# A change to a kernel

A Trainium2 kernel in raw Bass. Each change is traced through the code before it is run; then its result is given, and at the end why.

## The inputs

From the reference program:

~~~python
kernel_name = 'mk_decoder_preln_d1_seqx_r2_029c3d'
~~~

The reference program's inputs, by name, type and shape:

~~~text
x: float32 [4, 1024, 512]
ctx_1024: float32 [4, 1024, 512]
L0_attn_Wqkv: float32 [512, 1536]
L0_attn_bqkv: float32 [1536]
L0_attn_Wout: float32 [512, 512]
L0_attn_bout: float32 [512]
L0_xattn_wq: float32 [512, 512]
L0_xattn_bq: float32 [512]
L0_xattn_wk: float32 [512, 512]
L0_xattn_bk: float32 [512]
L0_xattn_wv: float32 [512, 512]
L0_xattn_bv: float32 [512]
L0_xattn_wo: float32 [512, 512]
L0_xattn_bo: float32 [512]
L0_xattn_pos_bias: float32 [1024, 1024]
L0_xattn_gamma: float32 [512]
L0_xattn_beta: float32 [512]
L0_xattn_w1: float32 [512, 2048]
L0_xattn_b1: float32 [2048]
L0_xattn_w2: float32 [2048, 512]
L0_xattn_b2: float32 [512]
L0_ffn_w1: float32 [2048, 512]
L0_ffn_conv_w: float32 [2048, 1, 3]
L0_ffn_conv_b: float32 [2048]
L0_ffn_w2: float32 [512, 2048]
~~~

## The kernel

This version passes the check below. Parts that the changes do not touch are left out, as marked.

~~~python
import math
from contextlib import ExitStack
import concourse.bass as bass
from concourse import mybir
F32 = mybir.dt.float32
F32R = mybir.dt.float32r
BF16 = mybir.dt.bfloat16
I32 = mybir.dt.int32
ALU = mybir.AluOpType
ACT = mybir.ActivationFunctionType
AX = mybir.AxisListType
P = 128
B, T, D = 4, 1024, 512
HEADS, DH = 16, 32
HID = 2048
N = B * T
KB = D // P
TB = T // P
HALF = 512
# ... lines 20 to 26 stand in the diff
        return ctx.enter_context(nc.psum_tensor(f"{stage}_{name}", shape, dt))
    semaphores = []
# ... lines 29 to 35 stand in the diff
    return sb, ps, sem
def past(engine, sem, value):
    if not (isinstance(value, int) and value <= 0):
        engine.wait_ge(sem, value)
def half_of(rows, n):
    return rows.rearrange("(n t p) d -> n p t d", p=P, t=HT)[bass.ds(n, 1)].rearrange("a p t d -> p (a t) d")
def tile_of(rows, i):
    return rows.rearrange("(n p) d -> n p d", p=P)[bass.ds(i, 1)].rearrange("a p d -> p (a d)")
# ... lines 44 to 61 left out
    for _ in range(4):
# ... lines 63 to 67 left out
def project_qkv(nc, x, Wqkv, bqkv, ffn_w1, ffn_w2, qk_parts, v_rows, w1T_parts, w2T_parts, w_mean):
# ... lines 69 to 79 left out
    with ExitStack() as ctx:
        sb, ps, sem = memory(nc, ctx, "qkv")
# ... lines 82 to 90 left out
        w_raw = sb("w_raw", [P, KB, W3])
        w_hi = sb("w_hi", [P, KB, W3], F32R)
        w_lo = sb("w_lo", [P, KB, W3], F32R)
# ... lines 94 to 97 left out
        x_in = sb("x_in", [P, 2, HT, D])
# ... lines 99 to 123 left out
        w_loaded = [sem(f"w_loaded{c}") for c in range(KB)]
        bias_loaded = sem("bias_loaded")
        bias_ready = sem("bias_ready")
        w_hi_ready = sem("w_hi_ready")
        w_lo_ready = [sem(f"w_lo_ready{c}") for c in range(KB)]
        ident_step = sem("ident_step")
        x_loaded = [sem(f"x_loaded{h}") for h in range(2)]
# ... lines 131 to 150 left out
        with nc.Block() as block:
            @block.sync
            def _(sp):
                sp.dma_start(x_in[:, 0], x_half[0]).then_inc(x_loaded[0], 16)
                for c in range(KB):
                    sp.dma_start(w_raw[:, c], w_rows[:, c]).then_inc(w_loaded[c], 16)
                sp.dma_start(x_in[:, 1], x_half[1]).then_inc(x_loaded[1], 16)
                def pair(b, last):
                    for h in range(2):
                        n = b * 2 + h
                        if not last:
                            sp.wait_ge(norm_ready, (n + 1) * HT)
                            sp.dma_start(x_in[:, h], x_half[bass.ds(n + 2, 1)].rearrange("a p t d -> p (a t) d"))\
                              .then_inc(x_loaded[h], 16)
# ... lines 165 to 183 left out
            def _(pool):
# ... lines 185 to 189 left out
                for c in (1, 3):
                    pool.wait_ge(w_hi_ready, c + 1)
                    pool.tensor_tensor(w_lo[:, c], w_raw[:, c], w_hi[:, c].bitcast(F32), ALU.subtract).then_inc(w_lo_ready[c], 1)
# ... lines 193 to 234 left out
            def _(pe):
# ... lines 236 to 259 left out
                def products(n, h, weights):
                    for f in range(PER_HALF):
# ... lines 262 to 267 left out
                        for c in range(KB):
                            if f == 0:
                                pe.wait_ge(w_lo_ready[c], 1)
# ... lines 271 to 295 left out
            def _(act):
# ... lines 297 to 335 left out
                def round_w(c):
                    act.wait_ge(w_loaded[c], 16)
                    act.copy(w_hi[:, c], w_raw[:, c]).then_inc(w_hi_ready, 1)
# ... lines 339 to 349 left out
            def _(dve):
                dve.sem_inc(acc_read, ACC)
                dve.sem_inc(xlo_ready, 2)
                def normalise(n, h):
                    s0 = n * STEPS
                    for t in range(HT):
                        dve.bn_stats(stats[:, h, t], x_in[:, h, t]).then_inc(stat_step, 1)
# ... lines 357 to 362 left out
                    for t in range(HT):
                        dve.tensor_scalar(normed[:, h, t], x_in[:, h, t], moments[:, h, t, 0:1],
                                          rstd[:, h, t:t + 1], ALU.subtract, ALU.mult).then_inc(norm_ready, 1)
                def split_x(n, h):
                    for c in range(KB):
# ... lines 368 to 370 left out
                        dve.tensor_tensor(xT_lo[:, h, c], turned[:, c % 2], xT_hi[:, h, c].bitcast(F32),
                                          ALU.subtract).then_inc(xlo_ready, 1)
# ... lines 373 to 398 left out
                def pair(b, last, weights):
                    for h in range(2):
# ... lines 401 to 404 left out
                        for f in range(PER_HALF):
# ... lines 406 to 410 left out
                            if f == (LATE if late else 1) and not last:
                                dve.wait_ge(turned_ready, (n + 1) * KB)
                                dve.wait_ge(x_loaded[h], (b + 2) * 16)
                                normalise(n + 2, h)
                def split_w(c):
                    dve.wait_ge(w_hi_ready, c + 1)
                    dve.tensor_tensor(w_lo[:, c], w_raw[:, c], w_hi[:, c].bitcast(F32), ALU.subtract).then_inc(w_lo_ready[c], 1)
                dve.wait_ge(x_loaded[0], 16)
# ... lines 419 to 424 left out
                dve.wait_ge(x_loaded[1], 16)
                normalise(1, 1)
                pair(0, False, False)
                mean_weights()
# ... lines 429 to 435 stand in the diff
    G = T // QG
    NG = HEADS // GH
    SLOPE = 2.0 ** -(2.0 ** -(math.log2(HEADS) - 3))
    PER_GROUP = GH * JT
    UNITS = G * PER_GROUP
# ... lines 441 to 445 left out
    with ExitStack() as ctx:
        sb, ps, sem = memory(nc, ctx, "attend")
# ... lines 448 to 487 left out
        rdenT_ready = sem("rdenT_ready")
        out_ready = sem("out_ready")
# ... lines 490 to 495 stand in the diff
        o_dram = o_parts.rearrange("b g p s t -> (b g) p s t")
        def split(i):
# ... lines 498 to 500 left out
        def exists(turn, group, back):
            return not (isinstance(turn, int) and turn * G + group < back)
# ... lines 503 to 507 left out
        def final(turn):
            return isinstance(turn, int) and turn == TURNS - 1
        with nc.Block() as block:
            @block.sync
            def _(sp):
                def body(turn):
                    first = isinstance(turn, int) and turn == 0
                    for h in range(GH):
                        if not first:
                            sp.wait_ge(scores_ready, turn * UNITS - PER_GROUP + JT * (h + 1))
                        rows = slice(h * DH, (h + 1) * DH)
                        for stack, dram, order in ((k_stack, k_dram, (0, 0, 1)), (q_stack, q_dram, (0, 1, 0))):
                            for r, s in enumerate(order):
                                sp.dma_start(stack[r * DH:(r + 1) * DH, h].bitcast(F32),
                                             dram[bass.ds(turn, 1), rows, s].rearrange("a p t -> p (a t)"))\
                                  .then_inc(qk_loaded[h], 16)
                    for c in range(TB):
                        if not first:
# ... lines 526 to 534 stand in the diff
                identity(pool, ident[:, :], ident_step)
                pool.wait_ge(setup_step, HEADS)
                for b in range(1, B):
# ... lines 538 to 540 left out
                def tables(turn):
                    first = isinstance(turn, int) and turn == 0
                    if not first:
# ... lines 544 to 547 left out
                    for h in range(GH):
                        if not first:
# ... lines 550 to 553 left out
                                           ALU.mult).then_inc(table_ready, 1)
                def low_part(turn, qg):
                    group = turn * G + qg - 2
# ... lines 557 to 564 stand in the diff
                turns(pool, body)
                low_part(TURNS, 0)
                low_part(TURNS, 1)
            @block.tensor
            def _(pe):
                pe.wait_ge(ident_step, 2)
                def score(turn, i):
# ... lines 572 to 575 left out
                    if not (isinstance(u, int) and u < 2):
                        pe.wait_ge(probs_ready, u - 1)
                    queries = slice(qg * QG + j * P, qg * QG + (j + 1) * P)
                    for k in range(T // HALF):
                        last = pe.matmul(scores[:, i % 2, k * HALF:(k + 1) * HALF], q_stack[:, h, queries],
                                         k_stack[:, h, k * HALF:(k + 1) * HALF], start=True, stop=True)
                    last.then_inc(scores_ready, 1)
                def turn_probs(turn, i):
                    u = turn * UNITS + i
                    pe.wait_ge(probs_ready, u + 1)
                    for x in range(2):
                        if not (isinstance(u, int) and u == 0):
# ... lines 588 to 592 left out
                def times_v(turn, qg, c):
# ... lines 594 to 601 left out
                    for h in range(GH):
                        rows = slice(h * DH, (h + 1) * DH)
# ... lines 604 to 634 left out
            def _(act):
                def exp(turn, i):
# ... lines 637 to 641 left out
                    if i % PER_GROUP == 0 and exists(turn, qg, 2):
                        act.wait_ge(rden_ready, turn * G + qg - 1)
                    act.activation(probs[:, i % 2], scores[:, i % 2], ACT.Exp, bias=neg_max[:, i % 4:i % 4 + 1],
                                   scale=-1.0, accum_out=den[:, qg % 2, j, h:h + 1]).then_inc(probs_ready, 1)
                def copy(turn, i, x):
                    qg, h, j = split(i)
                    act.wait_ge(turned_ready[x], turn * UNITS + i + 1)
                    if i % PER_GROUP == 0 and exists(turn, qg, 2):
                        act.wait_ge(pv_step, (turn * G + qg - 1) * TB)
                    act.copy(probsT[:, qg % 2, x * HB:(x + 1) * HB, h, j * P:(j + 1) * P], turned[:, x]).then_inc(copied[x], 1)
                def round_out(turn, qg):
                    group = turn * G + qg - 2
                    act.wait_ge(out_ready, group + 1)
                    if not (isinstance(group, int) and group == 0):
                        act.wait_ge(out_stored, group * 16)
                    act.copy(out_parts[:, 0], out_full[:, :]).then_inc(out_hi_ready, 1)
                def store_out(turn, qg):
# ... lines 659 to 661 left out
                    act.dma_start(o_dram[bass.ds(to, 1), :, :, tg * QG:(tg + 1) * QG].rearrange("a p s t -> p (a s) t"),
                                  out_parts[:, :, :].bitcast(F32)).then_inc(out_stored, 16)
                def copy_den(turn, qg):
                    act.wait_ge(den_turned_ready, turn * G + qg)
# ... lines 666 to 691 left out
                act.wait_ge(out_stored, TURNS * G * 16)
            @block.vector
            def _(dve):
# ... lines 695 to 707 left out
                def copy(turn, i):
                    qg, h, j = split(i)
                    dve.wait_ge(turned_ready[1], turn * UNITS + i + 1)
                    if i % PER_GROUP == 0 and exists(turn, qg, 2):
                        dve.wait_ge(pv_step, (turn * G + qg - 1) * TB)
                    dve.tensor_copy(probsT[:, qg % 2, HB:TB, h, j * P:(j + 1) * P], turned[:, 1]).then_inc(copied[1], 1)
                def before(turn, i):
                    qg, k = i // PER_GROUP, i % PER_GROUP
                    if k == 0 and exists(turn, qg, 2):
                        group = turn * G + qg - 2
                        dve.wait_ge(rdenT_ready, group + 1)
                        if not (isinstance(group, int) and group == 0):
# ... lines 720 to 722 left out
                    if k == 1 and exists(turn, qg, 1):
                        group = turn * G + qg - 1
                        dve.wait_ge(probs_ready, (group + 1) * PER_GROUP)
                        if not (isinstance(group, int) and group == 0):
# ... lines 727 to 731 left out
                def body(turn):
                    for i in range(UNITS):
                        if not (final(turn) and i + 1 >= UNITS):
                            maximum(*shifted(turn, i, 1))
                        if not (isinstance(turn, int) and turn == 0 and i == 0):
# ... lines 737 to 739 left out
                        before(turn, i)
                maximum(0, 0)
                turns(dve, body)
# ... lines 743 to 749 stand in the diff
    GROUP = 32
    STACK = 3 * GROUP
    assert NH == TB
# ... lines 753 to 769 stand in the diff
        emb_bo = sb("emb_bo", [P, 2, D])
        stats = sb("stats", [P, HT, 6])
        moments = sb("moments", [P, HT, 2])
# ... lines 773 to 775 left out
        eT_hi = sb("eT_hi", [P, KB, HALF], F32R)
        eT_lo = sb("eT_lo", [P, KB, HALF], F32R)
# ... lines 778 to 787 left out
        w_raw = kT[:, :, :].rearrange("p (i a) (b n) -> p i (a b) n", i=2, n=D)
# ... lines 789 to 792 left out
        turned = ps("turned", [P, 2, HALF])
        acc = ps("acc", [P, HT, HALF])
        band_turned = ps("band_turned", [P, HALF])
        w_loaded = [sem(f"w_loaded{i}") for i in range(2)]
        biases_loaded = sem("biases_loaded")
        w_hi_ready, w_lo_ready = sem("w_hi_ready"), sem("w_lo_ready")
        ident_step = sem("ident_step")
        o_loaded, x_loaded, ctx_loaded = sem("o_loaded"), sem("x_loaded"), sem("ctx_loaded")
        x_biased = sem("x_biased")
        out_ready, k_ready, v_ready, q_ready = (sem(f"{m}_ready") for m in NAMES)
        out_read, k_read, v_read, q_read = (sem(f"{m}_read") for m in NAMES)
# ... lines 804 to 840 left out
        with nc.Block() as block:
            @block.sync
            def _(sp):
                def load(n, b, h):
                    past(sp, out_ready, n * HT)
                    for g in range(KB):
                        sp.dma_start(o_in[:, g].bitcast(F32), o_parts[bass.ds(b, 1), g, :, :, h * HALF:(h + 1) * HALF]
                                     .rearrange("a p s t -> p (a s) t")).then_inc(o_loaded, 16)
                    past(sp, out_read, n * HT)
                    sp.dma_start(x_in[:, :, :], half_of(x, n)).then_inc(x_loaded, 16)
                def load_ctx(n):
                    past(sp, emb_ready, n * HT)
                    sp.dma_start(ctx_in[:, :, :], half_of(ctx_rows, n)).then_inc(ctx_loaded, 16)
                def store(n):
                    sp.wait_ge(norm_ready, (n + 1) * HT)
                    sp.dma_start(half_of(x1_rows, n), x1[:, :, :]).then_inc(x1_stored, 16)
                    for t in range(HT):
                        sp.wait_ge(bo_added, n * HT + t + 1)
                        sp.dma_start(tile_of(emb_rows, n * HT + t), emb_bo[:, t % 2]).then_inc(emb_stored[t % 2], 16)
                def load_band(t):
                    past(sp, band_turned_ready, t - 1)
                    near, cols = near_columns(t)
                    sp.dma_start(band[:, t % 2, cols], pos_bias[t * P:(t + 1) * P, near[0] * P:(near[-1] + 1) * P])\
                      .then_inc(band_loaded[t % 2], 16)
                def store_band(t):
                    sp.wait_ge(ew_lo_ready, 2 * (t + 1))
# ... lines 867 to 878 stand in the diff
                load_ctx(1)
                def step(n, h, more, b):
                    if more == 2:
                        load(n + 2, b + 1, h)
# ... lines 883 to 890 left out
                    if h == 1:
                        for tile, cols, ready, stored in ((kT, ek_cols, ek_ready, ek_stored), (vT, ekv_cols, ekv_ready, ekv_stored)):
# ... lines 893 to 896 left out
                        sp.dma_start(sum_cols[bass.ds(b, 1)].rearrange("a i c p t -> p (a i c) t"),
# ... lines 898 to 901 left out
                sp.dma_start(e0_rows, e0_stack[:, :].bitcast(F32)).then_inc(e0_stored, 16)
# ... lines 903 to 913 left out
            def _(pool):
                for tile, vector in ((bias_out, bout), (bias_o, bo), (bias_q, bq)):
                    pool.dma_start(tile[:, :], row(vector, 0, D)).then_inc(biases_loaded, 16)
                with nc.allow_non_contiguous_dma(reason="small bias vectors"):
                    for tile, vector in ((bias_k, bk), (bias_v, bv)):
                        pool.dma_start(tile[:, :], columns(vector, 0, D)).then_inc(biases_loaded, 16)
# ... lines 920 to 926 stand in the diff
                    pool.wait_ge(ctx_loaded, (n + 1) * 16)
                    for t in range(HT):
                        i = n * HT + t
# ... lines 930 to 959 left out
            def _(pe):
# ... lines 961 to 965 left out
                def by_rows(hi, lo, m):
                    return [pair for c in range(KB) for pair in
                            ((hi(c), w_hi[m][:, c]), (hi(c), w_lo[m][:, c]), (lo(c), w_hi[m][:, c]))]
                def by_columns(hi, lo, m, cols):
# ... lines 970 to 976 stand in the diff
                        elif not (isinstance(n, int) and n == 0):
                            pe.wait_ge(q_read, (n - 2) * HT + t + 1)
                        toks = slice(t * P, (t + 1) * P)
                        product(acc[:, t], by_rows(lambda c: o_in[:, c, 0, toks], lambda c: o_in[:, c, 1, toks], "out"), out_ready)
# ... lines 981 to 987 left out
                def step(n, h, more, b):
                    if more:
                        out_products(n + 1)
                    hi, lo = lambda c: eT_hi[:, c], lambda c: eT_lo[:, c]
# ... lines 992 to 998 stand in the diff
                        else:
# ... lines 1000 to 1011 stand in the diff
                        product(acc[:, t], by_rows(lambda c: hi(c)[:, toks], lambda c: lo(c)[:, toks], "q"), q_ready)
                    turn_band(n)
                    if more:
                        turn(n + 1, (h + 1) % 2)
                def turn_band(t):
                    pe.wait_ge(far_ready, t + 1)
                    past(pe, ew_lo_ready, 2 * t)
                    for c in range(ADJ):
# ... lines 1020 to 1035 stand in the diff
                    for c in range(KB):
                        act.wait_ge(turned_ready, n * KB + c + 1)
                        act.copy(eT_hi[:, c], turned[:, c % 2]).then_inc(ehi_ready, 1)
                def step(n, h, more, b):
                    for tile, bias, ready, read, stored in ((kT, bias_k, k_ready, k_read, ek_stored),
# ... lines 1041 to 1045 left out
                        for f in range(KB):
                            act.wait_ge(ready, n * KB + f + 1)
                            act.activation(tile[:, f, h * HALF:(h + 1) * HALF], acc[:, f], ACT.Identity,
# ... lines 1049 to 1057 left out
                    for t in range(HT):
# ... lines 1059 to 1063 left out
                        act.dma_start(tile_of(expq_rows, i), expq[:, t % 2]).then_inc(expq_stored[t % 2], 16)
# ... lines 1065 to 1071 left out
                round_w(3, NAMES[3])
                steps(act, step)
            @block.vector
# ... lines 1075 to 1081 stand in the diff
                    s0 = n * STEPS
                    past(dve, x1_stored, n * 16)
                    for t in range(HT):
                        i = n * HT + t
                        dve.wait_ge(x_biased, i + 1)
                        dve.wait_ge(out_ready, i + 1)
                        dve.tensor_tensor(x1[:, t], acc[:, t], x_in[:, t], ALU.add).then_inc(out_read, 1)
                        dve.wait_ge(out_read, i + 1)
                        dve.bn_stats(stats[:, t], x1[:, t]).then_inc(stat_step, 1)
                    dve.wait_ge(stat_step, s0 + HT)
                    dve.sem_inc(wait_taken, 1)
                    for t in range(HT):
                        dve.bn_aggr(moments[:, t], stats[:, t]).then_inc(stat_step, 1)
                    dve.wait_ge(stat_step, s0 + 2 * HT)
                    rsqrt(dve, moments[:, :, 1], rstd[:, :], nt_half[:, :], nt_square[:, :], stat_step, s0 + 2 * HT)
                    past(dve, turned_ready, n * KB)
                    past(dve, bo_added, n * HT)
                    for t in range(HT):
                        dve.tensor_scalar(emb[:, t], x1[:, t], moments[:, t, 0:1], rstd[:, t:t + 1],
                                          ALU.subtract, ALU.mult).then_inc(norm_ready, 1)
# ... lines 1102 to 1108 left out
                def step(n, h, more, b):
# ... lines 1110 to 1136 left out
                    dve.tensor_tensor(ewT_lo[:, n % 2], band_turned[:, 0:ADJ * P], ewT_hi[:, n % 2].bitcast(F32), ALU.subtract)\
                        .then_inc(ew_lo_ready, 1)
                    part = e0_stack[GROUP:2 * GROUP, n * P:(n + 1) * P]
                    dve.tensor_tensor(part, band_turned[GROUP:2 * GROUP, ADJ * P:], part.bitcast(F32), ALU.subtract).then_inc(ew_lo_ready, 1)
                    if h == 1:
                        for f in range(KB):
                            dve.wait_ge(v_read, n * KB + f + 1)
                            dve.wait_ge(ek_ready, b * KB + f + 1)
                            dve.tensor_tensor(vT[:, f], vT[:, f], kT[:, f], ALU.mult).then_inc(ekv_ready, 1)
                        for f in range(KB):
# ... lines 1147 to 1155 stand in the diff
                steps(dve, step)
def mix_out(nc, ewT_parts, e0_rows, wo, gamma, beta, emb_rows, expq_rows, ek_cols, ekv_cols, sum_cols, a_rows):
    ADJ = 3
# ... lines 1159 to 1165 left out
    with ExitStack() as ctx:
        sb, ps, sem = memory(nc, ctx, "mix_out")
# ... lines 1168 to 1174 left out
        w_hi = sb("w_hi", [P, KB, D], F32R)
        w_lo = sb("w_lo", [P, KB, D], F32R)
# ... lines 1177 to 1190 left out
        w_raw = z[:, 0]
# ... lines 1192 to 1206 left out
        w_hi_ready, w_lo_ready = sem("w_hi_ready"), sem("w_lo_ready")
# ... lines 1208 to 1239 left out
        with nc.Block() as block:
            @block.sync
            def _(sp):
                def load_ew(t):
                    near = adjacent(t)
                    cols = slice((near[0] - t + 1) * P, (near[-1] - t + 2) * P)
                    for i, tile in enumerate((ewT_hi, ewT_lo)):
                        sp.dma_start(tile[:, t, cols].bitcast(F32), ewT_parts[t, :, i, cols]).then_inc(ew_loaded[t], 16)
# ... lines 1248 to 1252 left out
                def load_sums(b):
                    past(sp, sums_copied, b * 3)
                    sp.dma_start(sums_in[:, :, :, :].rearrange("p i c t -> p (i c) t"),
                                 sum_cols[bass.ds(b, 1)].rearrange("a i c p t -> p (a i c) t")).then_inc(sums_loaded, 16)
                def load_rows(b, t):
                    past(sp, read["den"], b * TB + t - 3)
                    sp.dma_start(expq_in[:, t % 4], tile_of(expq_rows, b * TB + t)).then_inc(expq_loaded[t % 4], 16)
                    past(sp, read["out"], b * TB + t - 3)
                    sp.dma_start(emb_in[:, t % 4], tile_of(emb_rows, b * TB + t)).then_inc(emb_loaded[t % 4], 16)
# ... lines 1262 to 1273 left out
                sp.dma_start(e0_stack[:, :].bitcast(F32), e0_rows).then_inc(e0_loaded, 16)
# ... lines 1275 to 1278 left out
                sp.dma_start(w_raw, wo.rearrange("(c p) n -> p c n", p=P)).then_inc(loaded, 16)
# ... lines 1280 to 1283 left out
            def _(pool):
# ... lines 1285 to 1296 left out
                def split_e(b, t, i):
# ... lines 1298 to 1300 left out
                    pool.tensor_tensor(e_lo[:, t, i], e_full[:, i], e_hi[:, t, i].bitcast(F32), ALU.subtract).then_inc(e_lo_ready, 1)
                def scale_and_shift(b, h, tiles):
# ... lines 1303 to 1309 left out
                    if HT - 1 in tiles:
                        pool.wait_ge(shifted, (n + 1) * HT)
                        pool.sem_inc(wait_taken, 1)
                        pool.dma_start(half_of(a_rows, n), z[:, h]).then_inc(stored[h], 16)
# ... lines 1314 to 1336 left out
                pool.dma_start(half_of(a_rows, 2 * B - 1), z[:, 1]).then_inc(stored[1], 16)
# ... lines 1338 to 1340 left out
            def _(pe):
# ... lines 1342 to 1390 left out
                def out_product(b, s):
                    t = s - LAG
                    pe.wait_ge(y_lo_ready, b * TB + t + 1)
                    if isinstance(t, int) and isinstance(b, int) and b == 0 and t == 0:
                        pe.wait_ge(w_lo_ready, 1)
# ... lines 1396 to 1425 left out
            def _(act):
# ... lines 1427 to 1442 left out
                def body(b, first, more):
                    for s in range(TB):
# ... lines 1445 to 1450 left out
                        if first and s == 0:
                            act.wait_ge(loaded, 16)
                            act.copy(w_hi[:, :, :], w_raw).then_inc(w_hi_ready, 1)
# ... lines 1454 to 1463 left out
            def _(dve):
                def split_sums(b):
                    for i in range(2):
                        dve.wait_ge(sums_hi, b * 2 + i + 1)
                        part = sums[2 * GROUP:STACK, i]
                        dve.tensor_tensor(part, sum_acc[2 * GROUP:STACK, i], part.bitcast(F32), ALU.subtract).then_inc(sums_split, 1)
                def split_y(b, t):
                    dve.wait_ge(y_hi_ready, b * TB + t + 1)
                    dve.tensor_tensor(yT_lo[:, t % 2], turned[:, 0], yT_hi[:, t % 2].bitcast(F32), ALU.subtract).then_inc(y_lo_ready, 1)
# ... lines 1473 to 1484 left out
                def residual(b, t):
# ... lines 1486 to 1496 left out
                    if k == HT - 1:
# ... lines 1498 to 1505 left out
                        else:
                            for j in range(HT):
                                dve.tensor_scalar(z[:, h, j], z[:, h, j], moments[:, j, 0:1], rstd[:, j:j + 1],
                                                  ALU.subtract, ALU.mult).then_inc(norm_ready, 1)
                def finish_last(h):
                    for j in range(HT):
                        dve.scalar_tensor_tensor(out=z[:, h, j], in0=z[:, h, j], scalar=moments[:, j, 0:1], in1=gamma_row[:, :],
                                                 op0=ALU.subtract, op1=ALU.mult).then_inc(last_scaled, 1)
# ... lines 1514 to 1517 left out
                def body(b, first, more):
                    for s in range(TB):
                        if not (first and s < LAG):
                            split_y(b, s - LAG)
                        if first and s == 1:
                            dve.wait_ge(w_hi_ready, 1)
                            dve.tensor_tensor(w_lo[:, :, :], w_raw, w_hi[:, :, :].bitcast(F32), ALU.subtract).then_inc(w_lo_ready, 1)
# ... lines 1525 to 1536 left out
def cross_ffn(nc, w1, b1, w2, b2, gamma, beta, a_rows, x1_rows, w_mean, x2_rows, xq_parts, x_units):
# ... lines 1538 to 1549 left out
    with ExitStack() as ctx:
        sb, ps, sem = memory(nc, ctx, "cross_ffn")
# ... lines 1552 to 1588 left out
        w_loaded = [sem(f"w_loaded{i}") for i in range(2)]
        rows_loaded = sem("rows_loaded")
        w_hi_ready, w_lo_ready = sem("w_hi_ready"), sem("w_lo_ready")
# ... lines 1592 to 1626 left out
        with nc.Block() as block:
            @block.sync
            def _(sp):
                def load_a(n, h):
                    past(sp, out_read, (n - 1) * HT)
                    sp.dma_start(a_in[:, h], half_of(a_rows, n)).then_inc(a_loaded[h], 16)
                load_a(0, 0)
                for k in range(CHUNKS):
                    past(sp, w_lo_ready, 2 * k - 1)
                    sp.dma_start(w1_raw[:, :, :], w1[:, k * W:(k + 1) * W].rearrange("(c p) n -> p c n", p=P))\
                        .then_inc(w_loaded[0], 16)
                    past(sp, w_lo_ready, 2 * k)
                    sp.dma_start(w2_raw[:, :, :], w2[k * W:(k + 1) * W, :].rearrange("(c p) n -> p c n", p=P))\
                        .then_inc(w_loaded[1], 16)
                def store(n):
                    sp.wait_ge(x2_ready, (n + 1) * HT)
                    sp.dma_start(half_of(x2_rows, n), z[:, :, :]).then_inc(stored, 16)
                def step(n, h, more, b):
                    if more:
                        load_a(n + 1, 1 - h)
                    if isinstance(n, int) and n == 0:
                        sp.wait_ge(w_lo_ready, 2 * CHUNKS)
# ... lines 1649 to 1670 left out
            def _(pool):
# ... lines 1672 to 1688 left out
            def _(pe):
# ... lines 1690 to 1710 left out
                def w2_product(n, j):
                    if isinstance(n, int) and n == 0 and j % (HB // CHUNKS) == 0:
                        pe.wait_ge(w_lo_ready, 2 * (j // (HB // CHUNKS)) + 2)
# ... lines 1714 to 1749 left out
            def _(act):
                def round_w(k):
                    for i, (hi, _, raw) in enumerate(chunk(k)):
                        act.wait_ge(w_loaded[i], (k + 1) * 16)
                        act.copy(hi, raw).then_inc(w_hi_ready, 1)
# ... lines 1755 to 1794 left out
            def _(dve):
                dve.sem_inc(alo_ready, 2)
                dve.wait_ge(rows_loaded, 4 * 16)
                def split_w(k):
                    for i, (hi, lo, raw) in enumerate(chunk(k)):
                        dve.wait_ge(w_hi_ready, 2 * k + i + 1)
                        dve.tensor_tensor(lo, raw, hi.bitcast(F32), ALU.subtract).then_inc(w_lo_ready, 1)
                def split_a(n):
                    for c in range(KB):
                        dve.wait_ge(ahi_ready, n * KB + c + 1)
                        dve.tensor_tensor(aT_lo[:, c], turned[:, c % 2], aT_hi[:, c].bitcast(F32), ALU.subtract).then_inc(alo_ready, 1)
# ... lines 1806 to 1812 left out
                def norm(n):
# ... lines 1814 to 1823 left out
                    for t in range(HT):
                        dve.scalar_tensor_tensor(out=z[:, t], in0=z[:, t], scalar=moments[:, t, 0:1], in1=gamma_row[:, :],
                                                 op0=ALU.subtract, op1=ALU.mult).then_inc(scaled, 1)
# ... lines 1827 to 1843 left out
                def quantise_x(n, t):
# ... lines 1845 to 1847 left out
                    dve.tensor_scalar(xn[:, :], z[:, t], x_moments[:, t, 0:1], x_rstd[:, t:t1], ALU.subtract, ALU.mult).then_inc(x_step, 1)
# ... lines 1849 to 1888 left out
def quantised_ffn(nc, w1T_parts, conv_w, conv_b, w2T_parts, w_mean, x2_rows, xq_parts, x_units, out_rows):
# ... lines 1890 to 1895 left out
    with ExitStack() as ctx:
        sb, ps, sem = memory(nc, ctx, "quantised_ffn")
# ... lines 1898 to 1925 left out
        w_loaded = [sem(f"w_loaded{i}") for i in range(2)]
# ... lines 1927 to 1957 left out
        with nc.Block() as block:
            @block.sync
            def _(sp):
# ... lines 1961 to 1969 left out
                sp.dma_start(w1T[:, :, :], w1T_parts.rearrange("k p n -> p k n")).then_inc(w_loaded[0], 16)
                sp.dma_start(w2T[:, :, :], w2T_parts.rearrange("f p n -> p f n")).then_inc(w_loaded[1], 16)
# ... lines 1972 to 1985 left out
            def _(pool):
# ... lines 1987 to 2017 left out
            def _(pe):
# ... lines 2019 to 2067 left out
                pe.wait_ge(w_loaded[0], 16)
                pe.wait_ge(w_loaded[1], 16)
                sequences(pe, body)
            @block.scalar
            def _(act):
# ... lines 2073 to 2112 left out
            def _(dve):
# ... lines 2114 to 2139 left out
                def dequantise(b, f):
# ... lines 2141 to 2144 left out
                    for s in range(2):
                        dve.wait_ge(h_ready, i * 2 + s + 1)
                        dve.tensor_tensor(y[:, f % 2, 1 + s * HALF:1 + (s + 1) * HALF], big[:, (f % 2) * 2 + s],
                                          unit_row[:, b % 2, s * HALF:(s + 1) * HALF], ALU.mult).then_inc(y_ready, 1)
# ... lines 2149 to 2178 left out
def decoder_layer(nc, x, ctx_1024, attn_Wqkv, attn_bqkv, attn_Wout, attn_bout, wq, bq, wk, bk, wv, bv, wo, bo, pos_bias,
# ... lines 2180 to 2182 left out
    def rows(tensor):
        return tensor.rearrange("b t d -> (b t) d")
    qk_parts = dram("qk_parts", [2, B, KB, P, 2, T])
    v_rows = dram("v_rows", [B, KB, T, P])
    o_parts = dram("o_parts", [B, KB, P, 2, T])
    x1_rows, emb_rows, expq_rows = (dram(name, [N, D]) for name in ("x1_rows", "emb_rows", "expq_rows"))
    ek_cols, ekv_cols = dram("ek_cols", [B, KB, P, T]), dram("ekv_cols", [B, KB, P, T])
    sum_cols = dram("sum_cols", [B, 2, KB, P, TB])
    a_rows, x2_rows = dram("a_rows", [N, D]), dram("x2_rows", [N, D])
    ewT_parts, e0_rows = dram("ewT_parts", [TB, P, 2, 3 * P]), dram("e0_rows", [96, T])
    xq_parts, x_units = dram("xq_parts", [N // P, P, D], BF16), dram("x_units", [N])
    w1T_parts, w2T_parts = dram("w1T_parts", [KB, P, HID], BF16), dram("w2T_parts", [HID // P, P, D], BF16)
# ... lines 2195 to 2203 stand in the diff
INPUTS = ["x", "ctx_1024", "L0_attn_Wqkv", "L0_attn_bqkv", "L0_attn_Wout", "L0_attn_bout",
          "L0_xattn_wq", "L0_xattn_bq", "L0_xattn_wk", "L0_xattn_bk", "L0_xattn_wv", "L0_xattn_bv",
          "L0_xattn_wo", "L0_xattn_bo", "L0_xattn_pos_bias", "L0_xattn_gamma", "L0_xattn_beta",
# ... lines 2207 to 2221 left out
~~~

## The check

Each version is built for the chip and then run in the instruction-level simulator with its race detector on. The run must end, and the outputs must be finite and agree with the reference within bounds. A version can fail by a data race, a semaphore race, a deadlock, NaN or inf, wrong values, a read of memory that it has not written, or a refusal by the build. The simulator fills memory that was never written with NaN and refuses most reads of bytes that still belong to an earlier tile.

## Change 1, to the kernel above

~~~diff
--- before.py
+++ after.py
@@ -20,7 +20,7 @@
 HT = HALF // P
 EPS = 1e-5
 RSQRT_SEED = float(0x5F3759DF)
-def memory(nc, ctx, stage):
+def memory(nc, ctx, stage, own=True):
     def sb(name, shape, dt=F32):
         return ctx.enter_context(nc.sbuf_tensor(f"{stage}_{name}", shape, dt))
     def ps(name, shape, dt=F32):
@@ -29,7 +29,8 @@
     def clear_semaphores():
         nc.clear_and_free_semaphores(semaphores)
         nc.all_engine_barrier()
-    ctx.callback(clear_semaphores)
+    if own:
+        ctx.callback(clear_semaphores)
     def sem(name):
         semaphores.append(nc.alloc_semaphore(f"{stage}_{name}"))
         return semaphores[-1]
@@ -429,7 +430,7 @@
                 for b in range(1, B - 1):
                     pair(b, False, True)
                 pair(B - 1, True, False)
-def attend(nc, qk_parts, v_rows, o_parts):
+def attend(nc, qk_parts, v_rows, o_parts, x, Wout, first):
     GH = P // DH
     QG = 2 * P
     JT = QG // P
@@ -490,6 +491,8 @@
         out_hi_ready = sem("out_hi_ready")
         out_lo_ready = sem("out_lo_ready")
         out_stored = sem("out_stored")
+        wout_loaded, wout_step = sem("wout_loaded"), sem("wout_step")
+        first_loaded = sem("first_loaded")
         q_dram = qk_parts[0].rearrange("b g p s t -> (b g) p s t")
         k_dram = qk_parts[1].rearrange("b g p s t -> (b g) p s t")
         v_dram = v_rows.rearrange("b g (c p) d -> (b g) p c d", p=P)
@@ -526,9 +529,18 @@
                             sp.wait_ge(pv_step, (turn * G - 1) * TB + c + 1)
                         sp.dma_start(v_in[:, c], v_dram[bass.ds(turn, 1), :, c].rearrange("a p d -> p (a d)"))\
                           .then_inc(v_loaded[c], 16)
+                def load_first():
+                    sp.wait_ge(wout_step, 2)
+                    sp.dma_start(first["x_in"][:, :, :], half_of(x, 0)).then_inc(first_loaded, 16)
+                    sp.wait_ge(out_stored, KB * G * 16)
+                    for g in range(KB):
+                        sp.dma_start(first["o_in"][:, g].bitcast(F32), o_parts[0, g, :, :, 0:HALF]).then_inc(first_loaded, 16)
                 turns(sp, body)
+                load_first()
+                sp.wait_ge(first_loaded, (KB + 1) * 16)
             @block.gpsimd
             def _(pool):
+                pool.dma_start(first["x_in"][:, :, :], Wout.rearrange("(c p) n -> p c n", p=P)).then_inc(wout_loaded, 16)
                 pool.iota(offsets[:, :], pattern=[[1, SPAN]], base=P - T, channel_multiplier=-1).then_inc(offsets_ready, 1)
                 for h in range(HEADS):
                     pool.memset(slopes[:, h // GH, h % GH:h % GH + 1], SLOPE ** h).then_inc(setup_step, 1)
@@ -557,8 +569,16 @@
                     pool.wait_ge(out_hi_ready, group + 1)
                     pool.tensor_tensor(out_parts[:, 1], out_full[:, :], out_parts[:, 0].bitcast(F32), ALU.subtract)\
                         .then_inc(out_lo_ready, 1)
+                def split_wout():
+                    raw = first["x_in"][:, :, :]
+                    pool.wait_ge(wout_loaded, 16)
+                    pool.tensor_copy(first["w_hi"][:, :, :], raw).then_inc(wout_step, 1)
+                    pool.wait_ge(wout_step, 1)
+                    pool.tensor_tensor(first["w_lo"][:, :, :], raw, first["w_hi"][:, :, :].bitcast(F32), ALU.subtract).then_inc(wout_step, 1)
                 def body(turn):
                     tables(turn)
+                    if isinstance(turn, int) and turn == 0:
+                        split_wout()
                     for qg in range(G):
                         if exists(turn, qg, 2):
                             low_part(turn, qg)
@@ -743,7 +763,7 @@
                 for i in range(PER_GROUP):
                     before(TURNS, i)
                 before(TURNS, PER_GROUP)
-def mix_in(nc, x, ctx_rows, o_parts, Wout, bout, wq, bq, wk, bk, wv, bv, bo, x1_rows, emb_rows, expq_rows, ek_cols, ekv_cols, sum_cols, pos_bias, ewT_parts, e0_rows):
+def mix_in(nc, x, ctx_rows, o_parts, first_in, bout, wq, bq, wk, bk, wv, bv, bo, x1_rows, emb_rows, expq_rows, ek_cols, ekv_cols, sum_cols, pos_bias, ewT_parts, e0_rows):
     STEPS = 2 * HT + RSQRT_STEPS
     NH = 2 * B
     ADJ = 3
@@ -753,17 +773,17 @@
     with ExitStack() as ctx:
         sb, ps, sem = memory(nc, ctx, "mix_in")
         NAMES = ("out", "k", "v", "q")
-        SOURCES = dict(out=Wout, k=wk, v=wv, q=wq)
-        w_hi = {m: sb(f"w{m}_hi", [P, KB, D], F32R) for m in NAMES}
-        w_lo = {m: sb(f"w{m}_lo", [P, KB, D], F32R) for m in NAMES}
+        SOURCES = dict(k=wk, v=wv, q=wq)
+        w_hi = {m: sb(f"w{m}_hi", [P, KB, D], F32R) for m in NAMES[1:]}
+        w_lo = {m: sb(f"w{m}_lo", [P, KB, D], F32R) for m in NAMES[1:]}
+        w_hi["out"], w_lo["out"] = first_in["w_hi"], first_in["w_lo"]
+        o_in, x_in = first_in["o_in"], first_in["x_in"]
         bias_out = sb("bias_out", [P, D])
         bias_o = sb("bias_o", [P, D])
         bias_q = sb("bias_q", [P, D])
         bias_k = sb("bias_k", [P, KB])
         bias_v = sb("bias_v", [P, KB])
         ident = sb("ident", [P, P])
-        o_in = sb("o_in", [P, KB, 2, HALF], F32R)
-        x_in = sb("x_in", [P, HT, D])
         ctx_in = sb("ctx_in", [P, HT, D])
         x1 = sb("x1", [P, HT, D])
         emb = sb("emb", [P, HT, D])
@@ -867,12 +887,9 @@
                     for i, tile in enumerate((ewT_hi, ewT_lo)):
                         near, cols = near_columns(t)
                         sp.dma_start(ewT_parts[t, :, i, cols], tile[:, t % 2, cols].bitcast(F32)).then_inc(ew_stored[t % 2], 16)
-                sp.dma_start(w_raw[:, 0], SOURCES["out"].rearrange("(c p) n -> p c n", p=P)).then_inc(w_loaded[0], 16)
-                load(0, 0, 0)
-                sp.wait_ge(o_loaded, KB * 16)
                 load_ctx(0)
                 for i, m in enumerate(NAMES[1:], 1):
-                    past(sp, w_lo_ready, i - 1)
+                    past(sp, w_lo_ready, i - 2)
                     sp.dma_start(w_raw[:, i % 2], SOURCES[m].rearrange("(c p) n -> p c n", p=P)).then_inc(w_loaded[i % 2], 16)
                 load(1, 0, 1)
                 store(0)
@@ -920,7 +937,7 @@
                 identity(pool, ident[:, :], ident_step)
                 pool.wait_ge(biases_loaded, 5 * 16)
                 def bias_x(n):
-                    pool.wait_ge(x_loaded, (n + 1) * 16)
+                    past(pool, x_loaded, n * 16)
                     for t in range(HT):
                         pool.tensor_tensor(x_in[:, t], x_in[:, t], bias_out[:, :], ALU.add).then_inc(x_biased, 1)
                 def embed(n):
@@ -970,7 +987,7 @@
                     return [pair for c in range(KB) for pair in
                             ((w_hi[m][:, c, cols], hi(c)), (w_lo[m][:, c, cols], hi(c)), (w_hi[m][:, c, cols], lo(c)))]
                 def out_products(n):
-                    pe.wait_ge(o_loaded, (n + 1) * KB * 16)
+                    past(pe, o_loaded, n * KB * 16)
                     for t in range(HT):
                         if isinstance(n, int) and n == 1:
                             pe.wait_ge(out_read, t + 1)
@@ -992,7 +1009,7 @@
                     pe.wait_ge(elo_ready, 2 + (n + 1) * KB)
                     first = isinstance(n, int) and n == 0
                     if first:
-                        pe.wait_ge(w_lo_ready, NAMES.index("k") + 1)
+                        pe.wait_ge(w_lo_ready, NAMES.index("k"))
                     for f in range(KB):
                         if more:
                             pe.wait_ge(out_read, (n + 1) * HT + f + 1)
@@ -1000,12 +1017,12 @@
                             pe.wait_ge(q_read, (n - 1) * HT + f + 1)
                         product(acc[:, f], by_columns(hi, lo, "k", slice(f * P, (f + 1) * P)), k_ready)
                     if first:
-                        pe.wait_ge(w_lo_ready, NAMES.index("v") + 1)
+                        pe.wait_ge(w_lo_ready, NAMES.index("v"))
                     for f in range(KB):
                         pe.wait_ge(k_read, n * KB + f + 1)
                         product(acc[:, f], by_columns(hi, lo, "v", slice(f * P, (f + 1) * P)), v_ready)
                     if first:
-                        pe.wait_ge(w_lo_ready, NAMES.index("q") + 1)
+                        pe.wait_ge(w_lo_ready, NAMES.index("q"))
                     for t in range(HT):
                         toks = slice(t * P, (t + 1) * P)
                         pe.wait_ge(v_read, n * KB + t + 1)
@@ -1020,16 +1037,15 @@
                         cols = slice(c * P, (c + 1) * P)
                         pe.transpose(band_turned[:, cols], band[:, t % 2, cols], ident[:, :])
                     pe.transpose(band_turned[0:STACK, ADJ * P:], e0_far[:, :], ident[:, :]).then_inc(band_turned_ready, 1)
-                pe.wait_ge(w_lo_ready, 1)
                 out_products(0)
                 turn(0, 0)
                 steps(pe, step)
             @block.scalar
             def _(act):
                 def round_w(i, m):
-                    act.wait_ge(w_loaded[i % 2], (i // 2 + 1) * 16)
+                    act.wait_ge(w_loaded[i % 2], (i + 1) // 2 * 16)
                     act.copy(w_hi[m][:, :, :], w_raw[:, i % 2]).then_inc(w_hi_ready, 1)
-                for i in range(3):
+                for i in range(1, 3):
                     round_w(i, NAMES[i])
                 act.wait_ge(biases_loaded, 5 * 16)
                 def round_emb(n, h):
@@ -1075,7 +1091,7 @@
             def _(dve):
                 dve.sem_inc(elo_ready, 2)
                 def split_w(i, m):
-                    dve.wait_ge(w_hi_ready, i + 1)
+                    dve.wait_ge(w_hi_ready, i)
                     dve.tensor_tensor(w_lo[m][:, :, :], w_raw[:, i % 2], w_hi[m][:, :, :].bitcast(F32), ALU.subtract)\
                         .then_inc(w_lo_ready, 1)
                 def residual_norm(n):
@@ -1147,9 +1163,8 @@
                             dve.wait_ge(ekv_ready, b * KB + f + 1)
                             sum_tiles(1, f, vT)
                 dve.wait_ge(biases_loaded, 5 * 16)
-                split_w(0, "out")
+                residual_norm(0)
                 split_w(1, "k")
-                residual_norm(0)
                 split_w(2, "v")
                 split_emb(0, 0)
                 split_w(3, "q")
@@ -2195,9 +2210,13 @@
     with ExitStack() as ctx:
         w_mean = ctx.enter_context(nc.sbuf_tensor("w_mean", [P, 2], F32))[:, :]
         project_qkv(nc, x, attn_Wqkv, attn_bqkv, w1, w2, qk_parts, v_rows, w1T_parts, w2T_parts, w_mean)
-        attend(nc, qk_parts, v_rows, o_parts)
-        mix_in(nc, rows(x), rows(ctx_1024), o_parts, attn_Wout, attn_bout, wq, bq, wk, bk, wv, bv, bo,
-               x1_rows, emb_rows, expq_rows, ek_cols, ekv_cols, sum_cols, pos_bias, ewT_parts, e0_rows)
+        with ExitStack() as carried:
+            sb, _, _ = memory(nc, carried, "carried", own=False)
+            first = dict(w_hi=sb("wout_hi", [P, KB, D], F32R), w_lo=sb("wout_lo", [P, KB, D], F32R),
+                         o_in=sb("o_in", [P, KB, 2, HALF], F32R), x_in=sb("x_in", [P, HT, D]))
+            attend(nc, qk_parts, v_rows, o_parts, rows(x), attn_Wout, first)
+            mix_in(nc, rows(x), rows(ctx_1024), o_parts, first, attn_bout, wq, bq, wk, bk, wv, bv, bo,
+                   x1_rows, emb_rows, expq_rows, ek_cols, ekv_cols, sum_cols, pos_bias, ewT_parts, e0_rows)
         mix_out(nc, ewT_parts, e0_rows, wo, gamma, beta, emb_rows, expq_rows, ek_cols, ekv_cols, sum_cols, a_rows)
         cross_ffn(nc, xw1, xb1, xw2, xb2, gamma, beta, a_rows, x1_rows, w_mean, x2_rows, xq_parts, x_units)
         quantised_ffn(nc, w1T_parts, conv_w, conv_b, w2T_parts, w_mean, x2_rows, xq_parts, x_units, rows(out))
~~~

### Trace

1. The hunks, in order.
 - `memory(..., own=True)`: the clear callback becomes optional.
 - `attend` signature: gains `x, Wout, first`.
 - `attend` semaphores: `wout_loaded`, `wout_step`, `first_loaded`.
 - `attend` sync: `load_first` fills `first["x_in"]` and `first["o_in"]` after `turns(sp, body)`, then waits `(KB + 1) * 16`.
 - `attend` gpsimd: a DMA of `Wout` into `first["x_in"]`; `split_wout` in body of turn 0 writes `w_hi`, `w_lo`.
 - `mix_in` allocations: the out weights, `o_in` and `x_in` come from `first_in`.
 - `mix_in` sync: the out load, `load(0, 0, 0)` and its wait go; `i - 1` becomes `i - 2`.
 - `mix_in` gpsimd and tensor: `x_loaded` and `o_loaded` thresholds drop by one half; `w_lo_ready` thresholds drop by one; the initial PE wait goes.
 - `mix_in` scalar and vector: `round_w` starts at 1 with `(i + 1) // 2 * 16`; `split_w` waits `i`; `residual_norm(0)` moves ahead of `split_w(1, "k")`.
 - `decoder_layer`: a `carried` ExitStack around both stages.

2. Names and shapes. `first` is also assigned inside `body(turn)` of sync and `tables(turn)` of gpsimd. Does that hide the dictionary? Those assignments are local to those functions; `load_first` and `split_wout` are siblings and resolve to `attend`'s parameter. The `x` used by `copy(turn, i, x)` and `for x in range(2)` is likewise local to its function. `x_in` is [128, HT=4, 512]; `Wout` as `"(c p) n -> p c n"` is [128, 4, 512]; `half_of(rows(x), 0)` is [128, 4, 512]. `o_parts[0, g, :, :, 0:HALF]` is [128, 2, 512], matching `o_in[:, g]`. All agree.

3. Wout path. Pool DMA raises `wout_loaded` to 16; `pool.wait_ge(wout_loaded, 16)`; `tensor_copy` to `w_hi` raises `wout_step` to 1; the pool waits 1; the subtraction raises it to 2. Only those two increments exist. Operands are SBUF, so GpSimd may touch them, and the passing `pool.tensor_tensor(w_lo[:, c], ...)` shows the engine writing F32R output. The copy goes F32 to F32R, a cast, so `w_hi` is rounded and `w_lo` is the remainder. The self-wait covers the Q7 ordering warning too.

4. Does `split_wout` run exactly once? It runs when `isinstance(turn, int) and turn == 0`. The definition of `turns` is left out. The sync body uses the same test as `first` to skip waits that would otherwise be `0 * UNITS - PER_GROUP + ...`, and `final(turn)` needs an integer too. The printed code is written for an integer first trip.

5. Overwriting `x_in`. Can the x DMA land while Pool still reads raw Wout? `sp.wait_ge(wout_step, 2)` is met only when the subtraction, the last reader, has completed. Closed by that line.

6. `o_in` load. The constant is `KB * G * 16` = 4*4*16 = 256. Groups are numbered `turn * G + qg`; batch 0 is turns 0 to 3, because HEADS/GH = 4 = KB, so groups 0 to 15 are exactly 16 stores. Could later stores fill the count before store 15 lands? `round_out` for group 16 waits `out_stored, group * 16` = 256 before rewriting `out_parts`, and its store follows that rewrite. Increments are serial, so 256 has one meaning. For group 1 it waits 16, likewise. Later stores go to other batches, so the DRAM reads do not overlap them.

7. Can sync block? `load_first` follows the last turn's loads, so no loads stand behind it. Act's stores need Pool's `low_part`, and that needs nothing from `load_first`. `first_loaded` receives 1 + 4 DMAs of 16 = 80, and the wait is 80, the full total, so the Trainium skill's warning about sharing a DMA semaphore (a partial count proves nothing) does not bite. Sync waits before the block ends and the stage's clear and barrier follow, so `mix_in` engines start with landed data.

8. Lifetime. `carried` opens after `project_qkv` has returned through its barrier and closes after `mix_in`. With `own=False` no semaphore is allocated there, so nothing needs clearing. The four tiles take 8192 + 8192 + 16384 + 8192 = 40960 bytes per partition. `mix_in` keeps its total. `attend` grows by 40 KiB; its allocations are left out, so that total cannot be formed.

9. `mix_in` loads. i=1 goes to `w_raw[:, 1]`, i=2 to `w_raw[:, 0]`, i=3 to `w_raw[:, 1]`. `past(sp, w_lo_ready, i - 2)` gives -1, 0, 1: only i=3 waits, for split "k", the last reader of slot 1 (its own wait on `w_hi_ready` 1 puts Act's copy before it). `round_w` waits: i=1 → 16 on slot 1, i=2 → 3//2 = 1 → 16 on slot 0, i=3 → 32 on slot 1. `split_w` waits 1, 2, 3 against Act's three increments. PE waits `NAMES.index` = 1, 2, 3. All counts match.

10. Half counters. `bias_x(0)` and `out_products(0)` skip, data being present. n=1 waits `x_loaded` 16 and `o_loaded` 64; `load(1, 0, 1)` gives 16 and 64. That load itself waits `out_ready` 4 and `out_read` 4, so neither carried tile is overwritten while half 0 reads it. n=7, the last, waits 112 and 448, seven loads. Lines 883-890 are left out and are not judged.

11. Reordered DVE. `residual_norm(0)` needs `x_biased` and `out_ready`; these come from Pool (biases and the carried x) and PE (the carried o and weights). None needs sync's weight loads. Then `split_w(1)` releases load i=3, after which sync does `load(1)` and `store(0)`. No cycle.

12. `w_raw` aliases `kT`. Act writes `kT[:, 2..3]` for half 0 over `w_raw[:, 1]`, which `split_w(3, "q")` reads after `split_emb(0, 0)`. Does anything hold Act? It waits `k_ready`; PE's k product for n=0 waits `out_read, (n + 1) * HT + f + 1` = 5 to 8, increments of `residual_norm(1)`, issued on DVE after `split_w(3)`. The Trainium skill describes VectorE's queue as strict FIFO. Slot 0 is covered: `split_w(2)` precedes `split_emb(0, 0)`, on whose `elo_ready` PE waits. This guard does not involve a changed count.

13. The removed PE wait `w_lo_ready, 1` guarded the out weights. Pool now writes them in `attend`; sync's wait on `wout_step` 2 and the stage barrier both precede PE's first product.

14. Weighing. No fault follows from the printed lines. The riskiest new access is the `o_in` read of `o_parts` during `attend`, closed by `sp.wait_ge(out_stored, KB * G * 16)` with `round_out`'s serial wait. What remains open is `attend`'s SBUF total and unseen counters. The forecast is a pass.

Verdict before the run: it passes the check (chance of passing: 85 in 100).

### Result

The version passed the check. It also gave the right result on a Trainium2 chip.

## Why change 1 passed

A near version failed with a data race:

~~~text
RaceCondition: Single-core race (core 0)
WRITE(carried_wout_hi) without proper synchronization with prior op READ(carried_wout_hi) which is Pool instruction #132, but this WRITE is only synchronized with Pool instructions through #131.
Prior Instruction I-3605 :  PL TensorTensor wait:S[attend_wout_step]>=1 out=[dt.float32r@carried_wout_lo_set:[[2048, 128], [1, 2048]]] in=[dt.float32@carried_x_in_set:[[2048, 128], [1, 2048]], dt.float32@carried_wout_hi_set:[[2048, 128], [1, 2048]]] op=AluOpType.subtract  update:S[attend_wout_step]++1
[cut]
~~~

From that version to this one:

~~~diff
--- before.py
+++ after.py
@@ -578,6 +578,4 @@
                 def body(turn):
                     tables(turn)
-                    if isinstance(turn, int) and turn == 0:
-                        split_wout()
                     if isinstance(turn, int) and turn == 0:
                         split_wout()
~~~

The carried tiles are the tightest place: `first["x_in"]` holds Wout first and x afterwards, and `first["w_hi"]` is written and read back on Pool. In the passing version `split_wout` runs once. `pool.wait_ge(wout_step, 1)` orders the copy before the subtraction, and sync's `sp.wait_ge(wout_step, 2)` holds the x load until the subtraction has finished reading both tiles.

The near version called `split_wout()` twice in the same body. Its second `tensor_copy` into `w_hi` waits only for `wout_loaded` at 16, already met, while the first subtraction may still be reading `w_hi`. The message names that pair: I-3605, the `subtract` that reads `carried_wout_hi`, and a WRITE synchronized only through Pool instruction #131 when the read is #132. Nothing waited for `wout_step` 2 before the second copy.

The deciding rule is in the message and in the GPSIMD page of the Trainium skill: program order on Pool does not order one instruction after the previous one's completion. A wait or an explicit drain must. The page's case is a core reading partitions that a different core wrote; here both instructions cover the same 128 partitions from the same start, so stale data on a chip is not shown. The near version on a chip: not run.

The trace in hindsight. Steps 3 and 5 decided it: the self-wait on `wout_step` 1, and the x load held at 2. Step 4 asked whether `split_wout` runs once, which is exactly what the near version broke, but it rested on the left-out `turns`. Step 6's 256 and step 7's 80 recount correctly, as do step 8's 40960 bytes. Step 11's "none needs sync's weight loads" holds on the printed lines. Step 12 leaned on VectorE's queue order and on left-out lines of DVE's step, where `residual_norm(1)` is called. The result settles step 8's open SBUF total and the unseen counters of step 10.

To carry over. When a change adds a Pool sequence that writes a tile and reads it back, check that every write of that tile, a repeated one included, comes behind a wait or an explicit drain that covers the last Pool read before it.
